# A change to a kernel

A Trainium2 kernel in Tile for eight cores. Each change is traced through the code before it is run; then its result is given, and at the end why.

## The inputs

From the reference program:

~~~python
kernel_name = 'mk_cond_resid_d2_seqx_r4_4d42ba'
~~~

The reference program's inputs, by name, type and shape, before any split over the cores:

~~~text
x: bfloat16 [32, 256, 256]
cond_1024: bfloat16 [32, 256]
L0_cond_base_up: bfloat16 [256, 256]
L0_cond_base_down: bfloat16 [256, 256]
L0_cond_ln_gamma: bfloat16 [256]
L0_cond_ln_beta: bfloat16 [256]
L0_cond_W1: bfloat16 [256, 256]
L0_cond_bias1: bfloat16 [256]
L0_cond_W2: bfloat16 [256, 8192]
L0_cond_bias2: bfloat16 [8192]
L1_cond_W: bfloat16 [256, 512]
L1_cond_b: bfloat16 [256]
L1_cond_alpha: bfloat16 [256]
~~~

## The kernel

This version passes the check below.

~~~python
import concourse.bass as bass
import concourse.tile as tile
from concourse import mybir
from concourse.masks import make_identity
from concourse.kernels.custom_comms.mesh import tile_mesh_allgather_device, tile_mesh_alltoall_device
from concourse.libnrt import PhysicalAddress, get_dma_mask_from_physical
from concourse.replica_groups import logical_to_physical_core_id
BF = mybir.dt.bfloat16
F32 = mybir.dt.float32
ACT = mybir.ActivationFunctionType
ALU = mybir.AluOpType
AX = mybir.AxisListType
CORES = ("core_a", "core_b", "hbm")
GROUP = [list(range(8))]
ALSO = {"j": "J", "l": "K", "P": "p", "E": "e", "M": "m", "R": "w", "c": "O", "C": "Q", "t": "r"}
ORDER = (
    "v-G1V-G0g1u-g0m1f1M0Z-s1B1Y-X-J1f0G2x1K1s0G3y1g2a1J0b1g3m2h1K0B0g1x0M3f2m1a0y0q1s2f1b0j2B2g0K2x2s1M0y2a2f3r1j1"
    "h0P1b2s3x1K1q0g2J3y1a1f0m2E1b1x3s0h2q2g1l3r0P0J0B3f2y3a3K0m1s2b3x0h1p2g3q1y0r2J2f1a0m3b0K2s1x2r1h3p1g0y2q3a2J1"
    "f3m0b2e0E2r3s3l1h0x1g2q0J3y1f0a1p3m2s0b1x3h2K3g1q2P0a3J0e1f2y3h1K0s2r0m1b3E3x0r2g3q1y0a0f1J2h3m3s1P2K2q3x2b0f3"
    "J1r1e0a2g0y2K1s3P1E2b2m0h0x1g2q0r3y1f0J3a1h2m2E1s0b1P3q2x3g1r0f2l3J0h1m1y3p0s2q1a3x0f1K0r2b3e3J2o1i1g3y0p2a0m3"
    "O1Q1b0e0h3g0x2S1h0K2q3m0a2f3y2q0f0E2b2s3o0i0R0P3g2j3t3h2O0Q0K3m2x3L1q2S0y3f2a3L2R2E3b3o2i2g3c2C2h3m3S2k2q3f3R1"
    "L0o3i3w3L3c3C3k3S3k1k0"
)
TOL_Z, TOL_MIN, TOL_MAX = 2.0 ** -10, 2.0 ** -6, 2.0 ** -4
SECANT = 0.85
def input_shard_spec():
    return {
        "x": (CORES, None, None),
        "L0_cond_W2": (None, CORES),
        "L0_cond_bias2": (CORES,),
    }
def kernel(tc, ins, outs):
    nc = tc.nc
    out = outs[0]
    pid = nc.sync.partition_id()
    from contextlib import ExitStack
    with ExitStack() as es:
        sb = es.enter_context(tc.sbuf_pool(name="sb", bufs=1))
        wk = es.enter_context(tc.sbuf_pool(name="wk", bufs=6))
        def tl(shape, dt, name):
            return sb.tile(shape, dt, name=name)
        def load(eng, name, shape, src, dt=BF):
            t = tl(shape, dt, name)
            eng.dma_start(out=t[:], in_=src)
            return t
        ident = tl([128, 128], BF, "ident")
        make_identity(nc, ident[:])
        mask = tl([32, 4], F32, "mask")
        warm = tl([1, 8], F32, "warm")
        nc.vector.memset(warm[:], 0.0)
        onerow = tl([1, 256], BF, "onerow")
        nc.vector.memset(onerow[:], 1.0)
        mhalf = tl([32, 1], F32, "mhalf")
        nc.vector.memset(mhalf[:], -0.5)
        hT = tl([128, 2, 32], BF, "hT")
        wsh = tl([128, 8, 32], BF, "wsh")
        wall = tl([128, 8, 32], BF, "wall")
        a1T = tl([32, 256], BF, "a1T")
        b2T = tl([32, 256], BF, "b2T")
        xT = tl([128, 2, 1024], BF, "xT")
        whT = tl([128, 2, 256], BF, "whT")
        wzT = tl([128, 2, 256], BF, "wzT")
        wuT = tl([128, 2, 256], BF, "wuT")
        leak = tl([128, 2], F32, "leak")
        nleak = tl([128, 2], F32, "nleak")
        leak0 = tl([128, 2], F32, "leak0")
        nleak0 = tl([128, 2], F32, "nleak0")
        dleak = tl([128, 2, 128], BF, "dleak")
        midT = tl([128, 2, 1024], BF, "midT")
        um = tl([32, 4, 256], BF, "um")
        vm = tl([32, 4, 256], BF, "vm")
        zT = tl([128, 4, 2, 256], BF, "zT")
        ident2 = tl([128, 128], BF, "ident2")
        nident = tl([128, 128], BF, "nident")
        H = [tl([128, 2, 258], BF, f"H{b}") for b in range(4)]
        psum = es.enter_context(tc.psum_pool(name="psum", bufs=4))
        def bank_a(shape, dt=F32):
            return psum.tile(shape, dt, name="A")
        def bank_b(shape, dt=F32):
            return psum.tile(shape, dt, name="B")
        def mm(*a, **k):
            nc.tensor.matmul(*a, skip_group_check=True, **k)
        def gate_z(p, b):
            for k in range(2):
                for o in range(2):
                    mm(p[:, o, :], wzT[:, k, o * 128:(o + 1) * 128], zT[:, b, k, :], start=o == 0 and k == 0, stop=o == 1 and k == 1)
        def gate_bias(p):
            for o in range(2):
                mm(p[:, o, :], brow[:, o * 128:(o + 1) * 128], onerow[:], start=False, stop=o == 1)
        EN = mybir.EngineType
        with tc.manual_schedule(engines={EN.PE, EN.SP, EN.Activation, EN.DVE, EN.Pool}):
            cond = load(nc.sync, "cond", [32, 256], ins["cond_1024"][:, :])
            vec = tl([128, 3, 2], BF, "vec")
            gam, bet, bi1 = (ins[k].rearrange("(p k) -> p k", k=2) for k in ("L0_cond_ln_gamma", "L0_cond_ln_beta", "L0_cond_bias1"))
            nc.sync.dma_start(out=vec[:, 0, :], in_=gam)
            nc.sync.dma_start(out=vec[:, 1, :], in_=bet)
            nc.sync.dma_start(out=vec[:, 2, :], in_=bi1)
            w1 = load(nc.sync, "w1", [128, 2, 256], ins["L0_cond_W1"].rearrange("(p k) i -> p k i", k=2))
            xt = tl([128, 8, 256], BF, "xt")
            xv = ins["x"].rearrange("b (h p) d -> p (b h) d", p=128)
            w2 = load(nc.sync, "w2", [128, 2, 1024], ins["L0_cond_W2"].rearrange("(p k) i -> p k i", k=2))
            nc.sync.dma_start(out=xt[:, 0:4, :], in_=xv[:, 0:4, :])
            bias2 = load(nc.sync, "bias2", [128, 8], ins["L0_cond_bias2"].rearrange("(p r) -> p r", r=8))
            wd = load(nc.sync, "wd", [128, 2, 256], ins["L0_cond_base_down"].rearrange("(k p) i -> p k i", p=128))
            wl = load(nc.sync, "wl", [128, 2, 512], ins["L1_cond_W"].rearrange("(k p) i -> p k i", p=128))
            h0 = load(nc.sync, "h0", [4, 256], ins["cond_1024"][bass.ds(pid * 4, 4), :])
            nc.sync.dma_start(out=xt[:, 4:8, :], in_=xv[:, 4:8, :])
            nc.scalar.activation(warm[:], warm[:], ACT.Gelu)
            zero = tl([128, 512], BF, "zero")
            nc.vector.memset(zero[:], 0.0)
            def keep_busy(n):
                t = bank_b([128, 512])
                for i in range(n):
                    nc.tensor.matmul(t[:], zero[:, 0:128], zero[:], start=True, stop=True)
            keep_busy(7)
            def tr(dst, srcs, eng):
                n = len(srcs) * 128
                t = bank_b([128, n], BF)
                for j, s in enumerate(srcs):
                    nc.tensor.transpose(t[:, j * 128:(j + 1) * 128], s, ident[:])
                eng(dst, t[:])
            vcopy, scopy = nc.vector.tensor_copy, nc.scalar.copy
            def x_pair(j):
                cs = slice(j * 512, (j + 1) * 512)
                for k in range(2):
                    tr(xT[:, k, cs], [xt[:, j * 4 + n, k * 128:(k + 1) * 128] for n in range(4)], (vcopy, scopy)[k])
            mid = {}
            def mid_base(j, l):
                mid[j, l] = bank_a([128, 512])
                for k in range(2):
                    mm(mid[j, l][:], wd[:, k, l * 128:(l + 1) * 128], xT[:, k, j * 512:(j + 1) * 512], start=k == 0, stop=False)
            def mid_end(j, l):
                mm(mid[j, l][:], b2T[:, l * 128:(l + 1) * 128], pair(um, j), start=False, stop=True)
                nc.scalar.activation(midT[:, l, j * 512:(j + 1) * 512], mid[j, l][:], ACT.Gelu)
            stat = wk.tile([32, 6], F32, name="stat")
            nc.vector.bn_stats(stat[:], cond[:])
            mv = wk.tile([32, 2], F32, name="mv")
            nc.vector.bn_aggr(mv[:], stat[:])
            vpe = wk.tile([32, 1], F32, name="vpe")
            nc.vector.tensor_scalar(vpe[:], mv[:, 1:2], 1e-5, None, op0=ALU.add)
            rstd = wk.tile([32, 1], F32, name="rstd")
            nc.gpsimd.tensor_tensor(rstd[:], vpe[:], mhalf[:], op=ALU.pow)
            nc.gpsimd.memset(mask[:], 1.0)
            nc.gpsimd.affine_select(out=mask[:], in_=mask[:], compare_op=ALU.is_ge, fill=0.0, base=0,
                                    pattern=[[-8, 4]], channel_multiplier=1)
            nc.gpsimd.affine_select(out=mask[:], in_=mask[:], compare_op=ALU.is_ge, fill=0.0, base=7,
                                    pattern=[[8, 4]], channel_multiplier=-1)
            for b in range(4):
                nc.gpsimd.memset(H[b][:], 0.0)
            cn = wk.tile([32, 256], BF, name="cn")
            nc.vector.tensor_scalar(cn[:], cond[:], mv[:, 0:1], rstd[:], op0=ALU.subtract, op1=ALU.mult)
            vecf = tl([128, 3, 2], F32, "vecf")
            nc.vector.tensor_copy(vecf[:, 0:2, :], vec[:, 0:2, :])
            cT = wk.tile([128, 2, 32], BF, name="cT")
            t = bank_b([128, 2, 32], BF)
            for k in range(2):
                nc.tensor.transpose(t[:, k, :], cn[:, k::2], ident[0:32, 0:32])
            keep_busy(1)
            for k in range(2):
                nc.vector.tensor_scalar(cT[:, k, :], t[:, k, :], vecf[:, 0, k:k + 1], vecf[:, 1, k:k + 1], op0=ALU.mult, op1=ALU.add)
            nc.vector.tensor_copy(vecf[:, 2, :], vec[:, 2, :])
            for i in range(2):
                t = bank_b([128, 32])
                for k in range(2):
                    nc.tensor.matmul(t[:], w1[:, k, i::2], cT[:, k, :], start=k == 0, stop=k == 1)
                nc.scalar.activation(hT[:, i, :], t[:], ACT.Gelu, bias=vecf[:, 2, i:i + 1])
            keep_busy(2)
            t = bank_b([128, 8, 32])
            w2v = w2[:].rearrange("p k (d r) -> p k d r", r=8)
            for r in range(8):
                for k in range(2):
                    nc.tensor.matmul(t[:, r, :], w2v[:, k, :, r], hT[:, k, :], start=k == 0, stop=k == 1)
            nc.vector.tensor_tensor(
                wsh[:].rearrange("p s (b r) -> p (s b) r", r=8), t[:].rearrange("p r b -> p b r"),
                bias2[:].unsqueeze(1).to_broadcast([128, 32, 8]), op=ALU.add)
            tile_mesh_alltoall_device(tc, wall[:], wsh[:], replica_groups=GROUP)
            nc.vector.tensor_scalar(ident2[:], ident[:], 2.0, None, op0=ALU.mult)
            nc.vector.tensor_scalar(nident[:], ident[:], -1.0, None, op0=ALU.mult)
            def rows(dst, s):
                t = bank_b([32, 256], BF)
                for k in range(2):
                    nc.tensor.transpose(t[:, k * 128:(k + 1) * 128], wall[:, 2 * s + k, :], ident[:])
                nc.vector.tensor_copy(dst[:], t[:])
            def low_rank_mm(s, src, j):
                ts = []
                for b in (2 * j, 2 * j + 1):
                    t = bank_b([32, 256])
                    for k in range(2):
                        nc.tensor.matmul(t[:], wall[:, 2 * s + k, :], src[:, k, b * 256:(b + 1) * 256], start=k == 0, stop=k == 1)
                    ts.append(t)
                return ts
            def low_rank_out(dst, ts, j, split):
                for q, t in enumerate(ts):
                    b = 2 * j + q
                    if split and q:
                        nc.scalar.activation(dst[:, b, :], t[:], ACT.Copy, scale=mask[:, b:b + 1])
                    else:
                        nc.vector.tensor_scalar(dst[:, b, :], t[:], mask[:, b:b + 1], None, op0=ALU.mult)
            def low_rank(dst, s, src, j, split):
                low_rank_out(dst, low_rank_mm(s, src, j), j, split)
            def pair(v, j):
                return v[:, 2 * j:2 * j + 2, :].rearrange("p b t -> p (b t)")
            def z_base(j, bank, split):
                cs = slice(j * 512, (j + 1) * 512)
                zp = []
                for l in range(2):
                    t = bank([128, 2, 256])
                    tf = t[:].rearrange("p b t -> p (b t)")
                    for k in range(2):
                        nc.tensor.matmul(tf, wuT[:, k, l * 128:(l + 1) * 128], midT[:, k, cs], start=k == 0, stop=False)
                    if l and split:
                        nc.tensor.matmul(tf, ident2[:], xT[:, l, cs], start=False, stop=False)
                    zp.append((t, tf))
                return zp
            def z_end(j, zp):
                for l in range(2):
                    nc.tensor.matmul(zp[l][1], a1T[:, l * 128:(l + 1) * 128], pair(vm, j), start=False, stop=True)
            def z_add(j, zp, l):
                nc.vector.scalar_tensor_tensor(zT[:, 2 * j:2 * j + 2, l, :], xT[:, l, j * 512:(j + 1) * 512].rearrange("p (b t) -> p b t", b=2),
                                               2.0, zp[l][0][:], op0=ALU.mult, op1=ALU.add)
            def z_copy(j, zp, l):
                nc.scalar.copy(zT[:, 2 * j:2 * j + 2, l, :], zp[l][0][:])
            x_pair(0)
            wu = load(nc.scalar, "wu", [128, 2, 256], ins["L0_cond_base_up"].rearrange("(k p) i -> p k i", p=128))
            alpha = load(nc.scalar, "alpha", [128, 2], ins["L1_cond_alpha"].rearrange("(k p) -> p k", p=128))
            brow = load(nc.scalar, "brow", [1, 256], ins["L1_cond_b"][:].unsqueeze(0))
            tr(wzT[:].rearrange("p k o -> p (k o)"), [wl[:, o, 256 + k * 128:256 + (k + 1) * 128] for k in range(2) for o in range(2)], vcopy)
            tr(whT[:].rearrange("p k o -> p (k o)"), [wl[:, o, k * 128:(k + 1) * 128] for k in range(2) for o in range(2)], scopy)
            mid_base(0, 0)
            mid_base(0, 1)
            x_pair(1)
            rows(b2T, 3)
            low_rank(um, 2, xT, 0, True)
            low_rank(um, 2, xT, 1, False)
            mid_end(0, 0)
            mid_end(0, 1)
            tr(wuT[:].rearrange("p k o -> p (k o)"), [wu[:, o, k * 128:(k + 1) * 128] for k in range(2) for o in range(2)], vcopy)
            mid_base(1, 0)
            mid_base(1, 1)
            mid_end(1, 0)
            mid_end(1, 1)
            rows(a1T, 0)
            low_rank(vm, 1, midT, 0, False)
            t = bank_b([128, 2, 4], BF)
            for k in range(2):
                nc.tensor.transpose(t[:, k, :], h0[:, k * 128:(k + 1) * 128], ident[0:4, 0:4])
            for b in range(4):
                nc.vector.tensor_copy(H[b][:, :, 1:2], t[:, :, b:b + 1])
            nc.gpsimd.tensor_scalar(leak[:], alpha[:], -1.0, 1.0, op0=ALU.mult, op1=ALU.add)
            nc.gpsimd.tensor_scalar(nleak[:], leak[:], -1.0, None, op0=ALU.mult)
            nc.gpsimd.tensor_scalar(leak0[:], leak[:], SECANT, None, op0=ALU.mult)
            nc.gpsimd.tensor_scalar(nleak0[:], leak[:], -SECANT, None, op0=ALU.mult)
            for k in range(2):
                nc.gpsimd.tensor_scalar(dleak[:, k, :], ident[:], leak[:, k:k + 1], None, op0=ALU.mult)
            z0 = z_base(0, bank_a, True)
            z_end(0, z0)
            z_add(0, z0, 0)
            nc.scalar.activation(warm[:], warm[:], ACT.Sigmoid)
            z_copy(0, z0, 1)
        obs = [tl([128, 512], BF, f"ob{b}") for b in range(4)]
        evs = [tl([128, 8, 512], BF, f"ev{b}") for b in range(4)]
        flag = tl([128, 4], BF, "flag")
        lim = tl([128, 4], F32, "lim")
        size = tl([128, 4], F32, "size")
        big = tl([128, 4], F32, "big")
        flags = tl([128, 8, 4], BF, "flags")
        ov = out.rearrange("(r b) (h p) d -> b p r h d", r=8, p=128)
        def flat(t):
            return t.rearrange("p k t -> p (k t)")
        if True:
            def gate_add(b, d):
                for k in range(2):
                    for o in range(2):
                        mm(P[b][:, o, 1:256], whT[:, k, o * 128:(o + 1) * 128], d[k], start=False, stop=o == 1 and k == 1)
            def evaluate(b, h, f=None):
                g = wk.tile([128, 2, 256], BF, name="g")
                nc.scalar.activation(g[:], P[b][:], ACT.Sigmoid)
                gz = wk.tile([128, 2, 256], BF, name="gz")
                nc.vector.tensor_tensor(gz[:], g[:], zT[:, b, :, :], op=ALU.mult)
                q = bank_b([128, 2, 256])
                for k in range(2):
                    mm(q[:, k, :], dleak[:, k, :], h[:, k, 1:257], start=k == 0, stop=False)
                mm(flat(q[:]), ident[:], flat(gz[:]), start=False, stop=True)
                if f is None:
                    f = wk.tile([128, 2, 256], BF, name="f")
                    f = f[:]
                nc.scalar.activation(f, q[:], ACT.Tanh)
                return f
            def residual(h, f):
                r = bank_b([128, 2, 256])
                mm(r[:], nident[:], h[:, :, 2:258], start=True, stop=False)
                mm(r[:], ident[:], f, start=False, stop=True)
                return r
            def newton(b, f, first=False):
                sq = wk.tile([128, 2, 256], BF, name="sq")
                nc.scalar.activation(sq[:], f, ACT.Square)
                J = wk.tile([128, 2, 256], BF, name="J")
                lk, nlk = (leak0, nleak0) if first else (leak, nleak)
                for k in range(2):
                    nc.gpsimd.tensor_scalar(J[:, k, :], sq[:, k, :], nlk[:, k:k + 1], lk[:, k:k + 1], op0=ALU.mult, op1=ALU.add)
                if first:
                    for k in range(2):
                        nc.vector.tensor_tensor_scan(H[b][:, k, 2:258], J[:, k, :], f[:, k, :], 0.0, op0=ALU.mult, op1=ALU.add)
                    return [H[b][:, k, 2:257] for k in range(2)]
                r = residual(H[b], f)
                d = wk.tile([128, 2, 256], BF, name="d")
                for k in range(2):
                    nc.vector.tensor_tensor_scan(d[:, k, :], J[:, k, :], r[:, k, :], 0.0, op0=ALU.mult, op1=ALU.add)
                nc.vector.tensor_tensor(H[b][:, :, 2:258], H[b][:, :, 2:258], d[:], op=ALU.add)
                return [d[:, k, 0:255] for k in range(2)]
            def rows_out(b, h, f):
                o_ps = bank_b([128, 256])
                for k in range(2):
                    mm(o_ps[:, k * 128:(k + 1) * 128], zT[:, b, k, h * 128:(h + 1) * 128], ident[:], start=k == 0, stop=False)
                for k in range(2):
                    mm(o_ps[:, k * 128:(k + 1) * 128], f(k, slice(h * 128, (h + 1) * 128)), ident[:], start=False, stop=k == 1)
                return o_ps
            def mean_abs(b):
                junk = wk.tile([128, 2, 256], BF, name="junk")
                nc.scalar.activation(junk[:], zT[:, b, :, :], ACT.Abs, accum_out=size[:, b:b + 1])
            def limits():
                nc.gpsimd.tensor_scalar(lim[:], size[:], TOL_Z / 512, TOL_MAX, op0=ALU.mult, op1=ALU.min)
                nc.gpsimd.tensor_scalar(lim[:], lim[:], TOL_MIN, None, op0=ALU.max)
            def peak_abs(b, r):
                nc.vector.tensor_reduce(big[:, b:b + 1], flat(r[:]), axis=AX.X, op=ALU.max, apply_absolute_value=True)
            def excess():
                nc.vector.tensor_tensor(flag[:], big[:], lim[:], op=ALU.subtract)
            def peak(b, h, f):
                r = wk.tile([128, 2, 256], BF, name="r")
                nc.vector.tensor_tensor(r[:], f, h[:, :, 2:258], op=ALU.subtract)
                peak_abs(b, r)
            def send(cc, b, n):
                for arm in tc.SwitchCoreId([mybir.EngineType.Pool, mybir.EngineType.SP], n=256):
                    me = arm.logical
                    rank = me % 8
                    node = arm.node_id_4
                    root = logical_to_physical_core_id(me - rank, node)
                    rpa = PhysicalAddress.from_phys(root, node_id=node)
                    if rank:
                        mask = get_dma_mask_from_physical(int(arm) % 128, root)
                        for h in range(2):
                            cs = slice(h * 256, (h + 1) * 256)
                            cc.remote_dma(evs[b][:, rank, cs], obs[b][:, cs], remote_sem=cc.sems[2 * b + h],
                                          pid=rpa.pnc, routing_id=rpa.rid, dma_engine_mask=mask)
                    else:
                        n_inc = sum(bin(get_dma_mask_from_physical(logical_to_physical_core_id(me + r, node), root)).count("1")
                                    for r in range(1, 8))
                        if n == 0:
                            cc.wait_entry_barrier(synchronizes=[e[:] for e in evs])
                        nc.sync.dma_start(out=ov[b, :, 0, :, :], in_=obs[b][:].rearrange("p (h d) -> p h d", h=2))
                        for h in range(2):
                            cs = slice(h * 256, (h + 1) * 256)
                            cc.wait_inc(cc.sems[2 * b + h], n_inc, acquire=[evs[b][:, :, cs]])
                            for r in (slice(1, 5), slice(5, 8)):
                                nc.sync.dma_start(out=ov[b, :, r, h, :], in_=evs[b][:, r, cs])
            first_it = dict(a=1, b=1, h=1, q=1, r=1, p=1, e=1, o=4, i=4, O=4, Q=4, S=4, w=4, k=4)
            count = {"S": 0}
            V = {}
            P = {}
            def new(name, b, it):
                t = V[name, b, it] = wk.tile([128, 2, 256], BF, name=name)
                return t
            def delta(b, it, k):
                if it == 0:
                    return H[b][:, k, 1:257]
                return V["d", b, it][:, k, 0:255]
            def step(kind, c):
                if c == "-":
                    if kind == "v":
                        V["v1"] = low_rank_mm(1, midT, 1)
                    elif kind == "u":
                        V["z1"] = z_base(1, bank_b, True)
                    elif kind == "V":
                        low_rank_out(vm, V["v1"], 1, False)
                    elif kind == "Z":
                        z_end(1, V["z1"])
                    elif kind == "Y":
                        z_add(1, V["z1"], 0)
                    else:
                        z_copy(1, V["z1"], 1)
                    return
                b = int(c)
                kind, moved = ALSO.get(kind, kind), kind in ALSO
                it = count[kind, b] = count.get((kind, b), first_it.get(kind, 0) - 1) + 1
                if kind == "B":
                    gate_bias(P[b])
                elif kind == "G":
                    P[b] = bank_a([128, 2, 256])
                    gate_z(P[b], b)
                elif kind in "ab":
                    k = "ab".index(kind)
                    for o in range(2):
                        mm(P[b][:, o, it > 1:256], whT[:, k, o * 128:(o + 1) * 128], delta(b, it - 1, k), start=False, stop=o == 1 and k == 1)
                elif kind == "g":
                    nc.scalar.activation(new("g", b, it)[:], P[b][:], ACT.Sigmoid)
                elif kind == "m":
                    (nc.gpsimd if moved else nc.vector).tensor_tensor(new("gz", b, it)[:], V["g", b, it][:], zT[:, b, :, :], op=ALU.mult)
                elif kind == "h":
                    q = V["q", b, it] = bank_b([128, 2, 256])
                    for k in range(2):
                        mm(q[:, k, :], dleak[:, k, :], H[b][:, k, 1:257], start=k == 0, stop=False)
                elif kind == "q":
                    mm(flat(V["q", b, it][:]), ident[:], flat(V["gz", b, it][:]), start=False, stop=True)
                elif kind == "f":
                    f = V["f", b, it] = new("f", b, it)[:]
                    nc.scalar.activation(f, V["q" if it else "gz", b, it][:], ACT.Tanh)
                elif kind == "s":
                    nc.scalar.activation(new("sq", b, it)[:], V["f", b, it], ACT.Square)
                elif kind in "JK":
                    J = new("J", b, it) if kind == "J" else V["J", b, it]
                    k = "JK".index(kind)
                    lk, nlk = (leak0, nleak0) if it == 0 else (leak, nleak)
                    (nc.vector if moved else nc.gpsimd).tensor_scalar(J[:, k, :], V["sq", b, it][:, k, :], nlk[:, k:k + 1], lk[:, k:k + 1], op0=ALU.mult, op1=ALU.add)
                elif kind == "r" and moved:
                    r = V["r0", b, it] = wk.tile([128, 256], BF, name="r0")
                    nc.vector.tensor_tensor(r[:], V["f", b, it][:, 0, :], H[b][:, 0, 2:258], op=ALU.subtract)
                elif kind == "r":
                    r = V["r0", b, it] = bank_b([128, 256])
                    mm(r[:], nident[:], H[b][:, 0, 2:258], start=True, stop=False)
                    mm(r[:], ident[:], V["f", b, it][:, 0, :], start=False, stop=True)
                elif kind == "p":
                    r = V["r1", b, it] = wk.tile([128, 256], BF, name="r1")
                    (nc.vector if moved else nc.gpsimd).tensor_tensor(r[:], V["f", b, it][:, 1, :], H[b][:, 1, 2:258], op=ALU.subtract)
                elif kind in "xy":
                    k = "xy".index(kind)
                    if it == 0:
                        nc.vector.tensor_tensor_scan(H[b][:, k, 2:258], V["J", b, it][:, k, :], V["f", b, it][:, k, :], 0.0, op0=ALU.mult, op1=ALU.add)
                    else:
                        if ("d", b, it) not in V:
                            new("d", b, it)
                        nc.vector.tensor_tensor_scan(V["d", b, it][:, k, :], V["J", b, it][:, k, :], V[f"r{k}", b, it][:], 0.0, op0=ALU.mult, op1=ALU.add)
                elif kind == "e":
                    (nc.gpsimd if moved else nc.vector).tensor_tensor(H[b][:, :, 2:258], H[b][:, :, 2:258], V["d", b, it][:], op=ALU.add)
                elif kind in "oi":
                    V[kind, b] = rows_out(b, "oi".index(kind), lambda k, sl: V["f", b, it][:, k, sl])
                elif kind in "OQ":
                    h = "OQ".index(kind)
                    (nc.vector.tensor_copy if moved else nc.scalar.copy)(obs[b][:, h * 256:(h + 1) * 256], V["oi"[h], b][:])
                elif kind == "S":
                    send(cc, b, count["S"])
                    count["S"] += 1
                elif kind == "w":
                    (nc.vector if moved else nc.gpsimd).tensor_tensor(new("w", b, it)[:], V["f", b, it], H[b][:, :, 2:258], op=ALU.subtract)
                elif kind == "k":
                    peak_abs(b, V["w", b, it])
                elif kind == "L":
                    mean_abs(b)
            with tc.collective(replica_groups=GROUP, shared_outs=[e[:] for e in evs] + [flags[:]], sems=9) as cc:
                with tc.manual_schedule(engines={EN.PE, EN.Activation, EN.DVE, EN.Pool}):
                    for i in range(0, len(ORDER), 2):
                        step(ORDER[i], ORDER[i + 1])
                    limits()
                    excess()
                cc.remote_dma_broadcast_einops(flags[:], flag[:], remote_sem=cc.sems[8], repeat="R p f -> S p R f")
                cc.wait_inc(cc.sems[8], 16, acquire=[flags[:]])
            def over(src, name):
                m = wk.tile([128, 1], BF, name=name + "m")
                nc.vector.tensor_reduce(m[:], src, axis=AX.X, op=ALU.max)
                t = bank_b([1, 128], BF)
                nc.tensor.transpose(t[:], m[:], ident[:])
                bad = wk.tile([1, 128], F32, name=name + "b")
                nc.vector.tensor_scalar(bad[:], t[:], 0.0, None, op0=ALU.is_le)
                v = wk.tile([1, 1], mybir.dt.int32, name=name)
                nc.vector.tensor_reduce(v[:], bad[:], axis=AX.X, op=ALU.min)
                return nc.values_load(v[:], min_val=0, max_val=1)
            with tc.If(over(flags[:].rearrange("p r f -> p (r f)"), "any") < 1):
                with tc.For_i(0, 8, 1):
                    for b in range(4):
                        gate_add(b, newton(b, evaluate(b, H[b])))
                for b in range(4):
                    peak(b, H[b], evaluate(b, H[b]))
                excess()
                with tc.If(over(flag[:], "own") < 1):
                    hs = tl([128, 2, 4], BF, "hs")
                    for b in range(4):
                        nc.vector.tensor_copy(hs[:, :, b:b + 1], H[b][:, :, 1:2])
                    with tc.For_i(0, 256, 1) as t:
                        p = bank_b([128, 2, 4])
                        for o in range(2):
                            os_ = slice(o * 128, (o + 1) * 128)
                            nc.tensor.matmul(p[:, o, :], brow[:, os_], onerow[:, 0:4], start=True, stop=False)
                            for k in range(2):
                                nc.tensor.matmul(p[:, o, :], whT[:, k, os_], hs[:, k, :], start=False, stop=False)
                            for k in range(2):
                                nc.tensor.matmul(p[:, o, :], wzT[:, k, os_], zT[:, :, k, bass.ds(t, 1)].rearrange("p b o -> p (b o)"), start=False, stop=k == 1)
                        g = wk.tile([128, 2, 4], F32, name="gs")
                        u = wk.tile([128, 2, 4], F32, name="us")
                        for o in range(2):
                            nc.scalar.activation(g[:, o, :], p[:, o, :], ACT.Sigmoid)
                            nc.vector.tensor_tensor(g[:, o, :], g[:, o, :], zT[:, :, o, bass.ds(t, 1)].rearrange("p b o -> p (b o)"), op=ALU.mult)
                            nc.vector.tensor_scalar(u[:, o, :], hs[:, o, :], leak[:, o:o + 1], None, op0=ALU.mult)
                        nc.vector.tensor_tensor(u[:], u[:], g[:], op=ALU.add)
                        nc.scalar.activation(hs[:], u[:], ACT.Tanh)
                        for b in range(4):
                            nc.vector.tensor_copy(H[b][:, :, bass.ds(t + 2, 1)], hs[:, :, b:b + 1])
                for b in range(4):
                    for h in range(2):
                        o_ps = rows_out(b, h, lambda k, sl: H[b][:, k, slice(sl.start + 2, sl.stop + 2)])
                        nc.scalar.copy(obs[b][:, h * 256:(h + 1) * 256], o_ps[:])
                    tile_mesh_allgather_device(tc, evs[b][:], obs[b][:], "R P F -> S P R F", replica_groups=GROUP)
                    for h in range(2):
                        nc.sync.dma_start(out=ov[b, :, :, h, :], in_=evs[b][:, :, h * 256:(h + 1) * 256])
~~~

## The check

Each version is built for the chip and then run in the instruction-level simulator with its race detector on. The run must end, and the outputs must be finite and agree with the reference within bounds. A version can fail by a data race, a semaphore race, a deadlock, NaN or inf, wrong values, a read of memory that it has not written, or a refusal by the build. The simulator fills memory that was never written with NaN and refuses most reads of bytes that still belong to an earlier tile. Tile gives a tile its slot at its first write; tiles of one tag take their slots in the order in which the code first writes them, while other ready work may be reordered; a deadlock over slots is found when the kernel is built.

## Change 1, to the kernel above

~~~diff
--- before.py
+++ after.py
@@ -14,12 +14,12 @@
 GROUP = [list(range(8))]
 ALSO = {"j": "J", "l": "K", "P": "p", "E": "e", "M": "m", "R": "w", "c": "O", "C": "Q", "t": "r"}
 ORDER = (
-    "v-G1V-G0g1u-g0m1f1M0Z-s1B1Y-X-J1f0G2x1K1s0G3y1g2a1J0b1g3m2h1K0B0g1x0M3f2m1a0y0q1s2f1b0j2B2g0K2x2s1M0y2a2f3r1j1"
-    "h0P1b2s3x1K1q0g2J3y1a1f0m2E1b1x3s0h2q2g1l3r0P0J0B3f2y3a3K0m1s2b3x0h1p2g3q1y0r2J2f1a0m3b0K2s1x2r1h3p1g0y2q3a2J1"
-    "f3m0b2e0E2r3s3l1h0x1g2q0J3y1f0a1p3m2s0b1x3h2K3g1q2P0a3J0e1f2y3h1K0s2r0m1b3E3x0r2g3q1y0a0f1J2h3m3s1P2K2q3x2b0f3"
-    "J1r1e0a2g0y2K1s3P1E2b2m0h0x1g2q0r3y1f0J3a1h2m2E1s0b1P3q2x3g1r0f2l3J0h1m1y3p0s2q1a3x0f1K0r2b3e3J2o1i1g3y0p2a0m3"
-    "O1Q1b0e0h3g0x2S1h0K2q3m0a2f3y2q0f0E2b2s3o0i0R0P3g2j3t3h2O0Q0K3m2x3L1q2S0y3f2a3L2R2E3b3o2i2g3c2C2h3m3S2k2q3f3R1"
-    "L0o3i3w3L3c3C3k3S3k1k0"
+    "v-G1V-G0g1u-g0m1f1M0Z-s1B1Y-X-J1f0G3x1K1s0G2y1g3a1j0b1g2K0m3B0g1x0M2f3m1a0y0B3s3f2b0j3h0K3g0x3h1q1s2y3a3f1B2J2"
+    "m0b3P1s1q0K2x2r1g3J1y2a2f0K1m3b2s0x1h3p0q3g2y1r0J0f3a1m2b1E1x0s3h2q2g1l0r3P3J3f2y0h1a0K3m1s2b0x3q1g0J2e0a3f1y3"
+    "r2K2s1x2E3b3h0j1g3r1m0P2K1q0x1h3p1f0y2a1a2s0p0y1b2m3g2E1b1e2q3g1j0r0m2f3K0m1h1x0s3p3q1r3y0f1h2J3q2a0P1s1K3x3b0"
+    "E0g0j1a3y3r1f2m0b3E3s2l1h0x1q0g3r2y1f0J2a1h3m3p2s0b1e1q3g1x2K2h1f3r0J0m1y2s3q1K0a2P0f1b2x0E2r3g2i1y0o1p3a0j3O1"
+    "m2b0Q1h2e0S1g0q2x3h0K3f2m0a3y3s2q0P2f0E3b3j2t2g3l2o0i0c0L0h3m3Q0S0x2q3y2f3a2L2R3E2b2o3R1g2i3c3L3R0h2m2Q3S3k0L1"
+    "q2f2k3o2R2i2c2k1Q2S2k2"
 )
 TOL_Z, TOL_MIN, TOL_MAX = 2.0 ** -10, 2.0 ** -6, 2.0 ** -4
 SECANT = 0.85
~~~

### Trace

1. The diff alters one thing, the string ORDER. The `step` decoder, ALSO, `first_it`, pools and `send` are unchanged. Touched by order: psum tags A (G tiles) and B (h, r, o, i), both bufs 4; wk tags g, gz, f, sq, J, d, r0, r1, w, junk, all bufs 6; H, obs, evs, size, big and `cc.sems[2*b+h]`.

2. Prologue: `v- G1 V- G0 g1 u- g0 m1 f1 M0 Z- s1 B1 Y- X- J1 f0 G3 ... G2`. G now runs 1, 0, 3, 2. Does G3 read zT of batch 3 before it is written? `Y-` and `X-` write zT[:, 2:4] for l=0 and l=1, and both precede G3 and G2. Tag A: four mid tiles, two z0 tiles, then P1, P0 over mid(1,*), and P3, P2 over the z0 tiles, whose readers `z_add` and `z_copy` are already issued. No cycle.

3. Is the bias added before each first gate update? B1 precedes a1, B0 precedes a0, B3 precedes a3 (end of line 1), B2 precedes a2 (line 2). Each B follows its own G and the it=0 g, as in the old string. `start=True` is only in `gate_z`, so later adds find set bits, as the Trainium skill's PSUM page states for matmuls without `first_mm`.

4. Iteration 0. Batch 3: `g3 m3 f3 s3 j3 K3 x3 y3 a3`, then b3. Batch 2: `g2 M2 f2 s2 J2 K2 x2 y2 a2 b2`. Batch 0: `j0 K0 x0 a0 y0 b0`; a0 reads only k=0, which x0 wrote. Batch 1: `J1 x1 K1 y1 a1 b1`. Each y follows its K.

5. Batch 1 later trips: h q f(1), P s r J K x y, a b E(1); h(2) follows E1. Then s j r K x p y a E b, g m h q f(3), P s j r l x y a b e(3), g h m q f(4). r and p of trips 2 and 3 each follow the preceding E. i1, o1 read f(4), matching `first_it` 4.

6. Batch 0: trip 1 `p0 r0 J0 x0 l0 y0 a0 b0 g0 e0`; h0(2) comes in line 3 after e0. Trip 2 `p0 j0 r0 K0 x0 y0 a0 b0 E0`. Trip 3 `h0 q0 f0 s0 r0 J0 K0 P0 x0 y0 a0 b0 e0`, then g0(4), h0(4), f0(4). The H reads lie after the updates.

7. Batch 3: x3(1), a3(2), y3(1), E3, b3, h3(2); x3(2) in line 3 and y3(2), E3 in line 4; r3, p3(3), x3, y3, E3(3), then h3(4), f3(4). Batch 2: `r2 K2 x2 P2 y2 a2 b2 e2`, h2(2), r2, J2, p2, x2, K2, y2, a2, b2, E2(2), h2(3), then j2 t2 l2 x2 y2 a2 E2 b2, g2, h2(4), f2(4) in line 6. x2(3) follows t2, which uses a wk r0 tile. Every batch has f 0..4 and e 1..3: the same Newton work.

8. Can tag B ask for a fifth slot? The v and u tiles are consumed before h0. First trips: h0,h1 live (2); r1 with h0 (2); h3,r0 (2); h2,r3 (2). Middle: h3,r0; h1,r3; h2,r1; h0,r2; h3,h1; h1,r0. At `r3 ... i1 ... o1`: three live. O1 and Q1 free two before h2. Last: i0 with h3, i3 with h2, then o2,i2. Peak is three at any of these allocations, so free-pool slots do not block.

9. Do the six-deep wk tags block? d allocations: 1,0,3,2,1,0,3,1,2,0,3,2. At the seventh (x3 trip 2) the first is free, last read by b1 and E1 earlier; at the ninth x3(1) is free, finished at E3 and b3; at the tenth x2(1) is free, finished at e2. f: at the eleventh (f3 trip 2) the fifth is free; f1(4) is sixteenth and keeps its slot until R1, and f2(4) is twentieth. J, sq, r1 die within one batch round; w has four tiles.

10. Engine legality: moved kinds M, E, K, p run on GpSimd with SBUF operands only; r in PSUM is read by VectorE. The scan takes one PSUM input, which the Trainium skill's PSUM page allows.

11. Sends: S1, S0, S3, S2. S1 is still first, so `n == 0` puts the entry barrier there. Each S follows its O/c and Q. Semaphores are indexed by b, not n; senders and root share the new order. R, k, L occur once for each batch, each k after its R, before `limits()` and `excess()`.

12. No missing or premature token was found. The riskiest new access is P3/P2 taking the z0 banks in swapped order with zT from `X-`; `Y- X-` before G3 closes it. The forecast is a pass.

Verdict before the run: it passes the check (chance of passing: 93 in 100).

### Result

The version passed the check.

## Why change 1 passed

A near version read memory that it had not written, or went out of bounds:

~~~text
concourse.bass_interp.WorkerFailure: Worker process crashed during simulation: 2 (exit code 1), 4 (exit code 1), 6 (exit code 1), 8 (exit code 1)
Worker 2 raised RuntimeError: Attempt to read data for sbuf tensor ob0_367 (id: 55) accessed memory that's uninitialized
(The other workers' errors are in this exception's `raised`, and on stderr.)
~~~

From that version to this one:

~~~diff
--- before.py
+++ after.py
@@ -19,5 +19,5 @@
     "r2K2s1x2E3b3h0j1g3r1m0P2K1q0x1h3p1f0y2a1a2s0p0y1b2m3g2E1b1e2q3g1j0r0m2f3K0m1h1x0s3p3q1r3y0f1h2J3q2a0P1s1K3x3b0"
     "E0g0j1a3y3r1f2m0b3E3s2l1h0x1q0g3r2y1f0J2a1h3m3p2s0b1e1q3g1x2K2h1f3r0J0m1y2s3q1K0a2P0f1b2x0E2r3g2i1y0o1p3a0j3O1"
-    "m2b0Q1h2e0S1g0q2x3h0K3f2m0a3y3s2q0P2f0E3b3j2t2g3l2o0i0c0L0h3m3S0Q0x2q3y2f3a2L2R3E2b2o3R1g2i3c3L3R0S3h2m2Q3k0L1"
+    "m2b0Q1h2e0S1g0q2x3h0K3f2m0a3y3s2q0P2f0E3b3j2t2g3l2o0i0c0L0h3m3Q0S0x2q3y2f3a2L2R3E2b2o3R1g2i3c3L3R0h2m2Q3S3k0L1"
     "q2f2k3o2R2i2c2k1Q2S2k2"
 )
~~~

The permuted ORDER holds because each batch's tokens keep their producers ahead of their consumers. The break that the near version made is at the send. `step` traces instructions in string order, and `send` reads `obs[b]` in two 256-column halves, `obs[b][:, cs]`; on rank 0 it reads the whole tile. The first half is written by `O` or `c`, the second by `Q` or `C`. A send traced before its `Q` or `C` has no write of the second half to depend on.

The near version had `o0i0c0L0h3m3S0Q0`, so columns 256 to 511 of `ob0` were unwritten when `S0` was traced. Its message names exactly `ob0` as uninitialized. It also had `R0S3h2m2Q3`, the same fault for batch 3, though the printed message names only `ob0`. This version has `Q0S0` and `Q3S3`, and the other two already ran `O1...Q1...S1` and `c2k1Q2S2`.

Send order itself is free: semaphores are `cc.sems[2 * b + h]`, indexed by batch, and `n` counts the sends in string order, so `n == 0` places the entry barrier at whichever send comes first, here `S1`, before any receive. The rule comes from the code and the message. The swapped G3 and G2 are safe because `Y-` and `X-` write `zT[:, 2:4]` first, and the readers of the z0 tiles whose tag A banks they take are already issued. Tag B never needs more than three live banks.

On a chip. No chip run of this version is shown, and a pass in the simulator leaves that open.

The trace in hindsight. The forecast was right. Step 11 decided it: "Each S follows its O/c and Q" is the property that the near version broke. Step 12 ranked the G3/G2 bank swap as riskiest, but the near run shows the place of each send relative to its `Q` to be a real place of failure. Step 10 is false in "moved kinds M, E, K, p": only M and E are keys of ALSO; K and p are unmoved kinds whose default engine is GpSimd, while their moved forms l and P run on VectorE. The operands are in SBUF either way, so its conclusion stands. Step 5 gives batch 1's second trip as "s j r K x p y a E b", but the string has `a1` before `y1`; this is harmless, since `a1` reads only the k=0 half of `d`, which `x1` wrote. Step 3's "`start=True` is only in `gate_z`" holds for the `P` banks alone: the `h`, `r`, `o` and `i` tokens also start groups, in tag B banks. The recounts of step 8 (peak three in tag B) and step 9 (twelve d tiles, twenty f tiles) agree with the string. The pass settles the slot question for the build.

To carry over. When an issue-order string is permuted, check for each send that every part of its source buffer has its writing token earlier in the string, both halves included, besides the bank and slot counts.
